# Attention stage: completion semaphores for storing the last head's projected rows from a two-buffer ring, and where the stage waits for those stores

A Trainium2 kernel in raw Bass, reviewed for correctness before it was run.

## The reference

~~~python
import numpy as np
import jax
import jax.numpy as jnp
def _softmax(x, axis=-1):
    return jax.nn.softmax(x, axis=axis)
def _gelu(x):
    return jax.nn.gelu(x, approximate=True)
def _silu(x):
    return jax.nn.silu(x)
def _sigmoid(x):
    return jax.nn.sigmoid(x)
def _layernorm(x, axis=-1, eps=1e-05):
    m = jnp.mean(x, axis=axis, keepdims=True)
    v = jnp.var(x, axis=axis, keepdims=True)
    return (x - m) / jnp.sqrt(v + eps)
def _scatter_add(tgt, idx, src, axis=0):
    return tgt.at[idx].add(src)
def _segment_sum(src, seg, n):
    return jax.ops.segment_sum(src, seg, n)
kernel_name = 'mk_gnn_ffn_d2_gnn_r16_b27157'
def setup_inputs(seed: int=0):
    np.random.seed(seed)
    _w = jnp.asarray
    def _rec_inputs():
        import jax
        import jax.numpy as jnp
        _gk = jax.random.key(seed)
        x = -0.0003019 + 1 * jax.random.normal(jax.random.fold_in(_gk, 1), (1250, 1024), jnp.float32)
        src = jax.random.randint(jax.random.fold_in(_gk, 2), (20000,), 0, 1250, jnp.int32)
        dst = jax.random.randint(jax.random.fold_in(_gk, 3), (20000,), 0, 1250, jnp.int32)
        _o = jnp.argsort(dst, stable=True)
        src = src[_o]
        dst = dst[_o]
        return (x, src, dst)
    x, src, dst = _rec_inputs()
    def _L0_gnn_setup():
        import jax, jax.numpy as jnp
        import numpy as np
        N, IN_FEAT, OUT_FEAT, HEADS, E = (1250, 1024, 256, 4, 20000)
        NEG_SLOPE = 0.2
        key = jax.random.key(seed)
        k1, k2, k3, k4, k5, k6 = jax.random.split(key, 6)
        h = jax.random.normal(k1, (N, IN_FEAT), dtype=jnp.float32)
        src = jax.random.randint(k2, (E,), 0, N, dtype=jnp.int32)
        dst = jax.random.randint(k3, (E,), 0, N, dtype=jnp.int32)
        W = jax.random.normal(k4, (HEADS, IN_FEAT, OUT_FEAT), dtype=jnp.float32) * (1.0 / np.sqrt(IN_FEAT))
        a_l = jax.random.normal(k5, (HEADS, OUT_FEAT), dtype=jnp.float32) * (1.0 / np.sqrt(OUT_FEAT))
        a_r = jax.random.normal(k6, (HEADS, OUT_FEAT), dtype=jnp.float32) * (1.0 / np.sqrt(OUT_FEAT))
        return {'h': h, 'W': W, 'a_l': a_l, 'a_r': a_r, 'src': src, 'dst': dst}
    _L0_gnn_all = _L0_gnn_setup()
    _L0_gnn_in = {k: v for k, v in _L0_gnn_all.items() if k in ('W', 'a_l', 'a_r')}
    del _L0_gnn_all
    def _L0_ffn_setup():
        import jax, jax.numpy as jnp
        import numpy as np
        N_HEADS = 4
        RAILS = 64
        RAIL_W = 16
        MULT = 4
        N_EMBD = RAILS * RAIL_W
        B, T = (4, 128)
        key = jax.random.key(seed)
        k1, k2, k3, k4 = jax.random.split(key, 4)
        x = jax.random.normal(k1, (B, T, N_EMBD), dtype=jnp.float32)
        rail_maker = jax.random.normal(k2, (N_HEADS, RAILS, RAIL_W, RAIL_W), dtype=jnp.float32) * 0.02
        rail_up_proj = jax.random.normal(k3, (N_HEADS, RAILS, RAIL_W * MULT, RAIL_W), dtype=jnp.float32) * 0.02
        w_cproj = jax.random.normal(k4, (N_EMBD, N_EMBD * MULT * N_HEADS), dtype=jnp.float32) * 0.02
        return {'x': x, 'rail_maker': rail_maker, 'rail_up_proj': rail_up_proj, 'w_cproj': w_cproj}
    _L0_ffn_all = _L0_ffn_setup()
    _L0_ffn_in = {k: v for k, v in _L0_ffn_all.items() if k in ('rail_maker', 'rail_up_proj', 'w_cproj')}
    del _L0_ffn_all
    def _L1_gnn_setup():
        import jax, jax.numpy as jnp
        import numpy as np
        N = 1250
        E = 20000
        D_IN = 1024
        D_OUT = 1024
        key = jax.random.key(seed)
        k1, k2, k3, k4 = jax.random.split(key, 4)
        x = jax.random.normal(k1, (N, D_IN), dtype=jnp.float32)
        edge_index = jax.random.randint(k2, (2, E), 0, N, dtype=jnp.int64)
        W = jax.random.normal(k3, (D_OUT, D_IN), dtype=jnp.float32) * (1.0 / np.sqrt(D_IN))
        b = jax.random.normal(k4, (D_OUT,), dtype=jnp.float32) * 0.01
        return {'x': x, 'edge_index': edge_index, 'W': W, 'b': b}
    _L1_gnn_all = _L1_gnn_setup()
    _L1_gnn_in = {k: v for k, v in _L1_gnn_all.items() if k in ('W', 'b')}
    del _L1_gnn_all
    def _L1_ffn_setup():
        import jax, jax.numpy as jnp
        import numpy as np
        HIDDEN = 1024
        INTER = 256
        N_EXPERTS = 8
        def geglu(x, w1, w2, w3):
            return jax.nn.gelu(x @ w1, approximate=False) * (x @ w2) @ w3
        key = jax.random.key(seed)
        ks = jax.random.split(key, 8)
        s = 0.02
        x = jax.random.normal(ks[0], (2, 128, HIDDEN), dtype=jnp.float32)
        w1s = jax.random.normal(ks[1], (HIDDEN, INTER), dtype=jnp.float32) * s
        w2s = jax.random.normal(ks[2], (HIDDEN, INTER), dtype=jnp.float32) * s
        w3s = jax.random.normal(ks[3], (INTER, HIDDEN), dtype=jnp.float32) * s
        W1 = jax.random.normal(ks[4], (N_EXPERTS, HIDDEN, INTER), dtype=jnp.float32) * s
        W2 = jax.random.normal(ks[5], (N_EXPERTS, HIDDEN, INTER), dtype=jnp.float32) * s
        W3 = jax.random.normal(ks[6], (N_EXPERTS, INTER, HIDDEN), dtype=jnp.float32) * s
        Wg = jax.random.normal(ks[7], (HIDDEN, N_EXPERTS), dtype=jnp.float32) * s
        return {'x': x, 'w1s': w1s, 'w2s': w2s, 'w3s': w3s, 'W1': W1, 'W2': W2, 'W3': W3, 'Wg': Wg}
    _L1_ffn_all = _L1_ffn_setup()
    _L1_ffn_in = {k: v for k, v in _L1_ffn_all.items() if k in ('w1s', 'w2s', 'w3s', 'W1', 'W2', 'W3', 'Wg')}
    del _L1_ffn_all
    return {'x': x, 'src': src, 'dst': dst, 'L0_gnn_W': _L0_gnn_in['W'], 'L0_gnn_a_l': _L0_gnn_in['a_l'], 'L0_gnn_a_r': _L0_gnn_in['a_r'], 'L0_ffn_rail_maker': _L0_ffn_in['rail_maker'], 'L0_ffn_rail_up_proj': _L0_ffn_in['rail_up_proj'], 'L0_ffn_w_cproj': _L0_ffn_in['w_cproj'], 'L1_gnn_W': _L1_gnn_in['W'], 'L1_gnn_b': _L1_gnn_in['b'], 'L1_ffn_w1s': _L1_ffn_in['w1s'], 'L1_ffn_w2s': _L1_ffn_in['w2s'], 'L1_ffn_w3s': _L1_ffn_in['w3s'], 'L1_ffn_W1': _L1_ffn_in['W1'], 'L1_ffn_W2': _L1_ffn_in['W2'], 'L1_ffn_W3': _L1_ffn_in['W3'], 'L1_ffn_Wg': _L1_ffn_in['Wg']}
def reference(x, src, dst, L0_gnn_W, L0_gnn_a_l, L0_gnn_a_r, L0_ffn_rail_maker, L0_ffn_rail_up_proj, L0_ffn_w_cproj, L1_gnn_W, L1_gnn_b, L1_ffn_w1s, L1_ffn_w2s, L1_ffn_w3s, L1_ffn_W1, L1_ffn_W2, L1_ffn_W3, L1_ffn_Wg):
    import jax
    import jax.numpy as jnp
    def _L0_gnn_ref(h, W, a_l, a_r, src, dst):
        import jax, jax.numpy as jnp
        import numpy as np
        N, IN_FEAT, OUT_FEAT, HEADS, E = (1250, 1024, 256, 4, 20000)
        NEG_SLOPE = 0.2
        z = jnp.einsum('ni,hif->nhf', h, W)
        el = jnp.einsum('nhf,hf->nh', z, a_l)
        er = jnp.einsum('nhf,hf->nh', z, a_r)
        e = jax.nn.leaky_relu(el[src] + er[dst], NEG_SLOPE)
        m = jax.ops.segment_max(e, dst, num_segments=N)
        ex = jnp.exp(e - m[dst])
        s = jax.ops.segment_sum(ex, dst, num_segments=N)
        alpha = ex / s[dst]
        out = jax.ops.segment_sum(alpha[:, :, None] * z[src], dst, num_segments=N)
        return out.reshape(N, HEADS * OUT_FEAT)
    def _L0_ffn_ref(x, rail_maker, rail_up_proj, w_cproj):
        import jax, jax.numpy as jnp
        import numpy as np
        N_HEADS = 4
        RAILS = 64
        RAIL_W = 16
        MULT = 4
        N_EMBD = RAILS * RAIL_W
        B, T = (4, 128)
        b, t, _ = x.shape
        xr = x.reshape(b, t, RAILS, RAIL_W)
        y = jnp.einsum('btri,hrij->bthrj', xr, rail_maker)
        z = jnp.einsum('bthrj,hrkj->bthrk', y, rail_up_proj)
        h = jax.nn.gelu(z.reshape(b, t, -1), approximate=False)
        out = h @ w_cproj.T
        return out
    def _L1_gnn_ref(x, edge_index, W, b):
        import jax, jax.numpy as jnp
        import numpy as np
        N = 1250
        E = 20000
        D_IN = 1024
        D_OUT = 1024
        num_nodes = x.shape[0]
        self_idx = jnp.arange(num_nodes, dtype=edge_index.dtype)
        ei = jnp.concatenate([edge_index, jnp.stack([self_idx, self_idx], axis=0)], axis=1)
        row, col = (ei[0], ei[1])
        h = jnp.einsum('nd,od->no', x, W) + b
        deg = jnp.zeros((num_nodes,), dtype=h.dtype).at[row].add(1.0)
        deg_inv_sqrt = deg ** (-0.5)
        norm = deg_inv_sqrt[row] * deg_inv_sqrt[col]
        msg = norm[:, None] * h[col]
        out = jax.ops.segment_sum(msg, row, num_segments=num_nodes)
        return out
    def _L1_ffn_ref(x, w1s, w2s, w3s, W1, W2, W3, Wg):
        import jax, jax.numpy as jnp
        import numpy as np
        HIDDEN = 1024
        INTER = 256
        N_EXPERTS = 8
        def geglu(x, w1, w2, w3):
            return jax.nn.gelu(x @ w1, approximate=False) * (x @ w2) @ w3
        B, T, C = x.shape
        xf = x.reshape(-1, C)
        shared = geglu(xf, w1s, w2s, w3s)
        logits = xf @ Wg
        idx = jnp.argmax(logits, axis=-1)
        final = jnp.zeros_like(xf)
        for e in range(N_EXPERTS):
            y = geglu(xf, W1[e], W2[e], W3[e])
            final = final + jnp.where((idx == e)[:, None], y, 0.0)
        return (shared + final).reshape(B, T, C)
    edge_index = jnp.stack([src, dst])
    x = x + _L0_gnn_ref(_layernorm(x, axis=-1), L0_gnn_W, L0_gnn_a_l, L0_gnn_a_r, src, dst)
    x = x + _L0_ffn_ref(_layernorm(x, axis=-1)[None], L0_ffn_rail_maker, L0_ffn_rail_up_proj, L0_ffn_w_cproj)[0]
    x = x + _L1_gnn_ref(_layernorm(x, axis=-1), edge_index, L1_gnn_W, L1_gnn_b)
    x = x + _L1_ffn_ref(_layernorm(x, axis=-1)[None], L1_ffn_w1s, L1_ffn_w2s, L1_ffn_w3s, L1_ffn_W1, L1_ffn_W2, L1_ffn_W3, L1_ffn_Wg)[0]
    return x
_drawn_inputs = setup_inputs
def setup_inputs(seed=0):
    import zlib
    import numpy as np
    out = dict(_drawn_inputs(seed))
    spreads = {}
    factors = {'L0_ffn_rail_maker': 5.476,
     'L0_ffn_rail_up_proj': 5.202,
     'L0_ffn_w_cproj': 5.906,
     'L1_gnn_b': 4.796}
    for name, (base, spread) in spreads.items():
        noise = np.random.default_rng([zlib.crc32(name.encode()), seed]).standard_normal(out[name].shape)
        drawn = base * np.exp(spread * noise) if base else spread * noise
        out[name] = jnp.asarray(drawn.astype(out[name].dtype))
    for name, factor in factors.items():
        out[name] = (out[name] * factor).astype(out[name].dtype)
    return out
~~~

## The kernel before

This version failed with a semaphore race:

~~~text
SemaphoreRace: Activation (I-4273) waits for semaphore $179 att_z_stored >= 32, which can be met by SP (I-4014) (incremented it to 16), SP (I-4015) (incremented it to 32) and also by SP (I-4019) (incremented it to 48), SP (I-4020) (incremented it to 64): on hardware the wait may pass after either.
~~~

Parts that the change does not touch are left out, as marked.

~~~python
from contextlib import ExitStack
import concourse.bass as bass
from concourse import mybir
F32 = mybir.dt.float32
F32R = mybir.dt.float32r
F16 = mybir.dt.float16
I32 = mybir.dt.int32
U16 = mybir.dt.uint16
ALU = mybir.AluOpType
ACT = mybir.ActivationFunctionType
AX = mybir.AxisListType
NODES = 1250
DIM = 1024
EDGES = 20000
HEADS = 4
P = 125
TILES = NODES // P
CHUNKS = EDGES // P
GROUP = 6
GROUPS = (CHUNKS + GROUP - 1) // GROUP
HALF_C = CHUNKS // 2
HEAD_F = DIM // HEADS
KT = DIM // 128
BANK = 512
RAILS = 64
RAIL_W = 16
RAIL_UP = 64
PAIRS = RAILS // 2
EXPERTS = 8
INTER = 256
SLOT = 128
SLOTS = (NODES - EXPERTS) // SLOT + EXPERTS
EXTRAS = SLOTS - EXPERTS
SLOPE = 0.2
EPS = 1e-5
FAR = -1e30
TINY = 2.0 ** -90
EXPONENT = 0x7F800000
INVERT = 0x7F000000
XN_UP = 256.0
W_UP = 13
COMB_UP = 13
HID_UP = 5
H_UP = 14
WIDE = 112
LARGE = 2048
PICKS = 16
GATE_DOWN = 28
PART = KT * INTER
OUT_DOWN = 2.0 ** (GATE_DOWN - 2 * W_UP) / XN_UP
EARLY_F = DIM - HEAD_F
KEPT = TILES - 2
def desk_places():
    a, b, z = NODES, NODES, TILES * (HEAD_F + 1)
    lent = 3 * a + b + 3 * z
    row_a = [0, a, 2 * a, lent + 3 * b]
    row_b = [3 * a] + [lent + k * b for k in range(3)]
    zh = [3 * a + b + k * z for k in range(3)] + [lent + 3 * b + a]
    w_last = lent
    xt = [lent + KT * HEAD_F + k * KT * P for k in range(4)]
    rows = xt[3] + KT * P
    return {"row_a": row_a, "row_b": row_b, "zh": zh, "w": lent - 6 * DIM, "w_last": w_last, "xt": xt, "rows": rows,
            "z": rows + 2 * HEAD_F, "size": lent + 3 * b + a + z}
DESK = desk_places()
class Core:
# ... lines 66 to 68 left out
    def sb(self, name, shape, dt):
        return self.ctx.enter_context(self.nc.sbuf_tensor(f"{self.stage}_{name}", shape, dt))
    def ps(self, name, shape):
        return self.ctx.enter_context(self.nc.psum_tensor(f"{self.stage}_{name}", shape, F32))
    def sem(self, name):
        semaphore = self.nc.alloc_semaphore(f"{self.stage}_{name}")
# ... lines 75 to 84 left out
SPLIT = (("hi", "hi"), ("hi", "lo"), ("lo", "hi"))
def rows_to(queue, to, source, done):
    queue.dma_start(to[0:WIDE], source[0:WIDE]).then_inc(done, 16)
    queue.dma_start(to[WIDE:P], source[WIDE:P]).then_inc(done, 16)
def opening(nc, ident, room, counts, ct, cnt, deg, indeg, X_all, x, w, a_l, a_r, z_d, el, er, src, dst, maker, up, combs, scales, spare, eps, desk, xz_d, z_down):
    OCTETS = RAILS // 8
    LATE = 6
    X = X_all[0:P]
    with ExitStack() as ctx:
# ... lines 94 to 114 left out
        rows = desk[:, DESK["xt"][2]:DESK["xt"][2] + 2 * EARLY_F].rearrange("p (s f) -> p s f", s=2)
        rows_last = desk[:, DESK["rows"]:DESK["rows"] + 2 * HEAD_F].rearrange("p (s f) -> p s f", s=2)
        stat = c.sb("stat", [P, TILES, 2, 6], F32)
        mean_var, std, rstd = c.sb("mean_var", [P, TILES, 2], F32), c.sb("std", [P, TILES], F32), c.sb("rstd", [P, TILES], F32)
# ... lines 119 to 130 left out
        HALVES = (slice(0, BANK), slice(BANK, EARLY_F))
        HEADS_OF = ((0, 1), (2,))
# ... lines 133 to 162 left out
        stat_set, std_set, rstd_set, xn_set = c.sem("stat_set"), c.sem("std_set"), c.sem("rstd_set"), c.sem("xn_set")
        x_turned, z_sum, z_set = c.sem("x_turned"), c.sem("z_sum"), c.sem("z_set")
        z_stored, dots_set = c.sem("z_stored"), c.sem("dots_set")
        deg_set = c.sem("deg_set")
        w_summed, w_tops_set, w_step = c.sem("w_summed"), c.sem("w_tops_set"), c.sem("w_step")
        w_hi_set, w_lo_set, xt_hi_set, xt_lo_set = c.sem("w_hi_set"), c.sem("w_lo_set"), c.sem("xt_hi_set"), c.sem("xt_lo_set")
        eps_set = c.sem("eps_set")
        Z_UP = 14
# ... lines 171 to 176 left out
        with nc.Block() as block:
            @block.sync
            def _(sp):
                def x_load(t):
                    rows_to(sp, X[:, t, :], x[t * P:(t + 1) * P, :], x_in[t])
                sp.dma_start(src_i, src).then_inc(edges_in, 16)
                sp.dma_start(dst_i, dst).then_inc(edges_in, 16)
# ... lines 184 to 195 left out
                for lo, hi, room_of in ((0, 2, spare[0][:, 0:2 * DIM]), (2, KT, desk[:, DESK["w"]:DESK["w"] + 6 * DIM])):
                    sp.dma_start(desk[:, DESK["w_last"] + lo * HEAD_F:DESK["w_last"] + hi * HEAD_F].bitcast(F16).rearrange("p (k n f) -> p k n f", n=2, f=HEAD_F),
                                 room_of.bitcast(F16).rearrange("p (k n f) -> p k n f", n=2, f=DIM)[:, :, :, EARLY_F:DIM]).then_inc(w_packed, 16)
                for t in range(TILES):
# ... lines 200 to 202 left out
                    sp.wait_ge(u_ready, t + 1)
                    rows_to(sp, counts[t * P:(t + 1) * P, :], cnt[:, t, :], u_stored)
                    sp.wait_ge(z_set, 2 * t + 2)
                    rows_to(sp, z_d[t * P:(t + 1) * P, 0:EARLY_F], z[:], z_stored)
                    if t == 2:
                        sp.wait_ge(lo_set, 1)
# ... lines 209 to 213 left out
                sp.wait_ge(u_stored, 32 * TILES)
                sp.wait_ge(z_stored, 32 * TILES)
            @block.gpsimd
            def _(pool):
# ... lines 218 to 248 left out
            def _(dve):
# ... lines 250 to 370 left out
                def dots(t, half):
                    if t == 0:
                        dve.wait_ge(rows_in, 64)
                    if t or half:
                        dve.wait_ge(dots_set, 2 * t + half)
                    dve.wait_ge(z_set, 2 * t + half + 1)
                    for h in HEADS_OF[half]:
                        f = slice(h * HEAD_F, (h + 1) * HEAD_F)
                        for side_of, to in enumerate((el, er)):
                            dot = nc.vector.tensor_tensor_reduce(mixed[:, side_of, h, :], z[:, f], rows[0:P, side_of, f],
# ... lines 381 to 426 left out
            def _(pe):
# ... lines 428 to 447 left out
                def half_z(t, half):
                    pe.wait_ge(xt_lo_set, 2 * t + 2)
                    pe.wait_ge(z_set, 2 * t + half - 1)
                    for k in range(KT):
                        for x_part, w_part in SPLIT:
                            mm = nc.tensor.matmul(ps_z[:, half, 0:HEAD_F * len(HEADS_OF[half])], xt_of[t % 2][x_part][:, k, :],
                                                  wz_of[k][w_part][:, HALVES[half]],
                                                  start=(k == 0 and x_part == w_part), stop=(k == KT - 1 and x_part == "lo"))
                    mm.then_inc(z_sum, 1)
                def first_z():
                    pe.wait_ge(xt_lo_set, 2)
                    for k in range(KT):
# ... lines 460 to 462 left out
                        for half in range(2):
                            for x_part, w_part in SPLIT:
                                mm = nc.tensor.matmul(ps_z[:, half, 0:HEAD_F * len(HEADS_OF[half])], xt_of[0][x_part][:, k, :],
                                                      wz_of[k][w_part][:, HALVES[half]],
                                                      start=(k == 0 and x_part == w_part), stop=(k == KT - 1 and x_part == "lo"))
                            if k == KT - 1:
                                mm.then_inc(z_sum, 1)
                def turn_counts(t):
                    pe.wait_ge(f_ready, t + 1)
# ... lines 472 to 525 left out
            def _(act):
# ... lines 527 to 539 left out
                def x_hi(n):
                    act.wait_ge(x_turned, n + 1)
                    if n >= 2:
                        act.wait_ge(z_sum, 2 * n - 2)
                        act.wait_ge(xt_stored[n % 2], 16 * (n // 2))
                    for h in range(2):
                        nc.scalar.copy(xt_of[n % 2]["hi"][:, 4 * h:4 * h + 4, :],
                                       ps_t[:, h, :].rearrange("p (k f) -> p k f", f=128)[:, :, 0:P]).then_inc(xt_hi_set, 1)
                def z_copy(t, half):
                    act.wait_ge(z_sum, 2 * t + half + 1)
                    if t >= 1:
                        act.wait_ge(z_stored, 32 * t)
                        act.wait_ge(dots_set, 2 * t - 1 + half)
                    nc.scalar.activation(z[:, HALVES[half]], ps_z[:, half, 0:HEAD_F * len(HEADS_OF[half])], ACT.Copy,
                                         scale=z_down[0:P, 0:1]).then_inc(z_set, 1)
                def count_turned(t):
                    act.wait_ge(turned, t + 1)
# ... lines 557 to 600 left out
                        root(2, 3, LATE)
                    if t == 4:
                        root(3, LATE, TILES)
                    z_copy(t, 0)
                    if t == 0:
                        z_copy(t, 1)
                    count_turned(t)
                    if t >= 1:
                        z_copy(t, 1)
                    if t == 1:
                        act.wait_ge(scale_step, 3)
                        nc.scalar.activation(combs["hi"][:].rearrange("p o h f -> p (o h f)"), comb.rearrange("p o f -> p (o f)"),
                                             ACT.Copy, scale=up_scale[:, 0:1].bitcast(F32)).then_inc(hi_set, 1)
def attention(nc, X, ident, ct, cnt, z_d, el, er, deg, dis, stat_parts, spare, mean_var, std, rstd, rstd_up, eps, ps, rows_d, desk, xz_d, z_down):
    HALF_T = TILES // 2
    HALF = HALF_T * P
    ZW = HEAD_F + 1
    DEEP = 4
    TAKE_LAG = 3
    BANKS = 8
    with ExitStack() as ctx:
        c = Core(nc, ctx, "att")
        row_a = [desk[0:P, a:a + NODES] for a in DESK["row_a"]]
        row_b = [desk[0:P, a:a + NODES] for a in DESK["row_b"]]
        zh = [desk[0:P, a:a + TILES * ZW].rearrange("p (t f) -> p t f", f=ZW) for a in DESK["zh"]]
        w_last = desk[:, DESK["w_last"]:DESK["w_last"] + KT * HEAD_F].bitcast(F16).rearrange("p (k n f) -> p k n f", n=2, f=HEAD_F)
        rows_last = desk[0:P, DESK["rows"]:DESK["rows"] + 2 * HEAD_F].rearrange("p (s f) -> p s f", s=2)
        xt = [desk[:, DESK["xt"][k]:DESK["xt"][k] + KT * P] for k in (1, 0, 2, 3)]
        xt_of = [b.bitcast(F16).rearrange("p (n k f) -> p n k f", n=2, k=KT) for b in xt]
        z_last = [desk[0:P, DESK["z"] + k * HEAD_F:DESK["z"] + (k + 1) * HEAD_F] for k in range(2)]
        z_order = [TILES - 1, TILES - 2] + list(range(TILES - 2))
        xt_in = [c.sem(f"xt_in{k}") for k in range(4)]
        z_sum, z_set, z_dots, z_stored = [c.sem(n) for n in ("z_sum", "z_set", "z_dots", "z_stored")]
        max_el, top, peak = [c.sb(n, [P, TILES, HEADS], F32) for n in ("max_el", "top", "peak")]
        el_low = c.sb("el_low", [P, TILES, HEADS], F32)
        cols = c.sb("cols", [P, HEADS, 2, TILES], F32)
        col_a, col_b = [cols[:, :, k].rearrange("p h t -> p t h") for k in range(2)]
        lines, last_lines = c.sb("lines", [2 * (HEADS - 2) * TILES, P], F32), c.sb("last_lines", [2 * TILES, P], F32)
        lines_turned, lines_set, lines_out = c.sem("lines_turned"), c.sem("lines_set"), c.sem("lines_out")
        last_turned, last_set, last_out = c.sem("last_turned"), c.sem("last_set"), c.sem("last_out")
        warm, first_cells = c.sb("warm", [P, 1], F32), c.sb("first_cells", [P, HALF], F32)
        rows_in = [c.sem(f"rows_in{h}") for h in range(HEADS)]
        root = c.sb("root", [P, TILES], F32)
        total, inv = c.sb("total", [P, BANKS], F32), c.sb("inv", [P, BANKS], F32)
        far = c.sb("far", [P, 1], F32)
        z_in = [c.sem(f"z_in{k}") for k in range(HEADS)]
        edgeless, maxed, cols_set = c.sem("edgeless"), c.sem("maxed"), c.sem("cols_set")
        rows_turned, rows_set, far_set = c.sem("rows_turned"), c.sem("rows_set"), c.sem("far_set")
        ones_set, root_set, dis_set = c.sem("ones_set"), c.sem("root_set"), c.sem("dis_set")
        no_edge = [spare[k][0:P, 0:NODES] for k in range(2)]
        junk = [spare[k][0:P, NODES:NODES + NODES // 2].bitcast(mybir.dt.bfloat16) for k in range(2)]
        ps_row = [ps[:, 3 * k:3 * k + 3, :] for k in range(2)]
        ps_z = [ps[0:P, 6 + k, 0:HEAD_F] for k in range(2)]
        dot_junk = [spare[k][0:P, NODES + NODES // 2:NODES + NODES // 2 + HEAD_F // 2].bitcast(mybir.dt.bfloat16) for k in range(2)]
        LAST = HEADS - 1
        SWITCH, LOW_SWITCH = 5 * TILES, 3 * TILES
        LATE_MAX = {2 + 9 * t // 2: t for t in range(TILES)}
        LATE_COLS, LATE_LINES = SWITCH - 6, SWITCH - 4
        ps_line, ps_last = ps[0:2 * (HEADS - 2) * TILES, 6, :], ps[0:2 * TILES, 2, :]
        maxima = [(t, t, 0) for t in range(TILES)] + [(TILES + t, t, h) for t in range(TILES) for h in range(1, LAST)]
        maxima += [(2 * TILES + t, t, LAST) for t in range(TILES)]
        EARLY = LAST * TILES
        FIRST_COLS = TILES + 6
        def used_masks(j):
            if j < TILES:
# ... lines 666 to 678 left out
        def mask(act, m):
            if m >= 2:
                act.wait_ge(maxed, used_masks(m - 2))
            nc.scalar.activation(no_edge[m % 2], cnt[:, m % TILES, :], ACT.Relu, bias=far[:], scale=FAR).then_inc(edgeless, 1)
        DOTS_AT = {2 * i + 3: i for i in range(TILES)}
        Z_COPY_AT = {n if n < TILES else TILES + (n - TILES) // 2: i for n, i in DOTS_AT.items()}
        def last_dots(dve, i):
            dve.wait_ge(z_set, i + 1)
            if i >= 1:
                dve.wait_ge(z_dots, i)
            for k, to in enumerate((el, er)):
                dot = nc.vector.tensor_tensor_reduce(dot_junk[k], z_last[i % 2], rows_last[:, k, :], 1.0, 0.0, ALU.mult, ALU.add,
                                                     to[:, z_order[i], LAST:HEADS])
            dot.then_inc(z_dots, 1)
        def columns_of(dve, lo, hi, done):
            at = (slice(None), slice(None), slice(lo, hi))
            nc.vector.tensor_tensor(top[at], max_el[at], er[at], ALU.add).then_inc(cols_set, 1)
            dve.wait_ge(cols_set, done + 1)
            nc.vector.scalar_tensor_tensor(peak[at], top[at], SLOPE, top[at], ALU.mult, ALU.max).then_inc(cols_set, 1)
            dve.wait_ge(cols_set, done + 2)
            nc.vector.tensor_tensor(col_a[at], er[at], peak[at], ALU.subtract).then_inc(cols_set, 1)
            nc.vector.scalar_tensor_tensor(col_b[at], er[at], SLOPE, peak[at], ALU.mult, ALU.subtract).then_inc(cols_set, 1)
        with nc.Block() as block:
            @block.sync
            def _(sp):
                def xt_load(i):
                    if i >= 4:
                        sp.wait_ge(z_sum, i - 3)
                    sp.dma_start(xt[i % 4], xz_d[z_order[i]]).then_inc(xt_in[i % 4], 16)
                def z_store(i):
                    t = z_order[i]
                    sp.wait_ge(z_set, i + 1)
                    rows_to(sp, z_d[t * P:(t + 1) * P, LAST * HEAD_F:DIM], z_last[i % 2], z_stored)
                def z_load(h):
                    rows_to(sp, zh[h][:, :, 0:HEAD_F], z_d.rearrange("(t p) (h f) -> p h t f", p=P, h=HEADS)[:, h], z_in[h])
                xt_load(2)
                xt_load(3)
                z_load(0)
                for i in range(TILES):
                    if 4 <= i + 4 < TILES:
                        xt_load(i + 4)
                    z_store(i)
                    if i in (4, 8):
                        z_load(i // 4)
            @block.gpsimd
            def _(pool):
                for h in range(LAST):
                    one = nc.gpsimd.memset(zh[h][:, :, HEAD_F:ZW], 1.0)
                one.then_inc(ones_set, 1)
            @block.vector
            def _(dve):
                nc.vector.memset(far[:], -FAR).then_inc(far_set, 1)
                nc.vector.tensor_scalar(el_low[:, :, 0:LAST], el[:, :, 0:LAST], SLOPE, None, ALU.mult)
                for n in range(EARLY):
                    maximum(dve, n)
                    if n == FIRST_COLS:
                        dve.wait_ge(maxed, TILES)
                        columns_of(dve, 0, 1, 0)
                    if n in DOTS_AT:
                        last_dots(dve, DOTS_AT[n])
                dve.wait_ge(z_dots, TILES)
                nc.vector.tensor_scalar(el_low[:, :, LAST:HEADS], el[:, :, LAST:HEADS], SLOPE, None, ALU.mult)
                dve.wait_ge(maxed, EARLY)
                dve.wait_ge(root_set, 1)
                nc.vector.reciprocal(dis[:], root[:]).then_inc(dis_set, 1)
                dve.wait_ge(dis_set, 1)
            @block.scalar
            def _(act):
                def take_rows(n, row, h):
                    act.wait_ge(rows_turned, n + 1)
                    for a, w in ((0, 4), (4, 4), (8, TILES - 8)):
                        cp = nc.scalar.copy(row[h][:, a * P:(a + w) * P], ps_row[n % 2][0:P, a // 4, 0:w * P])
                    cp.then_inc(rows_set, 1)
                def z_copy(i):
                    act.wait_ge(z_sum, i + 1)
                    if i >= 2:
                        act.wait_ge(z_dots, i - 1)
                        act.wait_ge(z_stored, 32 * (i - 1))
                    nc.scalar.activation(z_last[i % 2], ps_z[i % 2], ACT.Copy, scale=z_down[0:P, 0:1]).then_inc(z_set, 1)
                nc.scalar.activation(root[:], deg[:], ACT.Sqrt, bias=1.0).then_inc(root_set, 1)
                act.wait_ge(far_set, 1)
                mask(act, 0)
                take_rows(0, row_a, 0)
                for m in range(1, 2 * TILES):
                    mask(act, m)
                    if m in Z_COPY_AT:
                        z_copy(Z_COPY_AT[m])
                    if m in (1, 2):
                        take_rows(m, row_a, m)
                    if m == TILES + 6:
                        take_rows(3, row_a, 0)
                    if m == TILES + 7:
                        take_rows(4, row_b, 0)
                take_rows(5, row_a, LAST)
                nc.scalar.activation(warm[:], far[:], ACT.Exp, scale=-1.0)
            @block.tensor
            def _(pe):
                def spread(n, col, h):
                    if n >= 2:
                        pe.wait_ge(rows_set, n - 1)
                    for t in range(TILES):
                        mm = nc.tensor.transpose(ps_row[n % 2][:, t // 4, (t % 4) * P:(t % 4 + 1) * P],
                                                 col[:, t, h:h + 1].broadcast_to((P, 128)), ident[0:P, 0:P])
                    mm.then_inc(rows_turned, 1)
                def last_z(i):
                    if i >= 2:
                        pe.wait_ge(xt_in[i % 4], 16 * ((i + 2) // 4))
                        pe.wait_ge(z_set, i - 1)
                    for k in range(KT):
                        for x_part, w_part in SPLIT:
                            mm = nc.tensor.matmul(ps_z[i % 2], xt_of[i % 4][:, x_part == "lo", k, :], w_last[:, k, w_part == "lo", :],
                                                  start=(k == 0 and x_part == w_part), stop=(k == KT - 1 and x_part == "lo"))
                    mm.then_inc(z_sum, 1)
                spread(0, el, 0)
                spread(1, el, 1)
# ... lines 794 to 799 left out
                spread(4, col_b, 0)
                pe.wait_ge(z_dots, TILES)
                spread(5, el, LAST)
        cells = cnt[:].rearrange("p t d -> p (t d)").bitcast(F32)
        rows_of = [row_b[h] for h in (LAST - 1, LAST)]
        sums_of = zh[LAST].rearrange("p t f -> p (t f)")
        pieces = [[rows_of[0][:, k * HALF:(k + 1) * HALF] for k in range(2)] + [first_cells[:], spare[1][0:P, NODES:NODES + HALF]]
                  + [rows_of[1][:, k * HALF:(k + 1) * HALF] for k in range(2)] + [sums_of[:, k * HALF:(k + 1) * HALF] for k in range(DEEP)],
# ... lines 808 to 814 left out
        def wt(m):
            return pieces[m >= SWITCH][6 + m % DEEP]
        low_set, arg_set, exp_set, wt_set = c.sem("low_set"), c.sem("arg_set"), c.sem("exp_set"), c.sem("wt_set")
        used, taken, inv_step = c.sem("wt_used"), c.sem("att_taken"), c.sem("inv_step")
        parts_set, layer_set, std_set, rstd_set = c.sem("parts_set"), c.sem("layer_set"), c.sem("std_set"), c.sem("rstd_set")
        xn = [spare[1][0:P, k * DIM:(k + 1) * DIM] for k in range(2)]
        xn_set = c.sem("xn_set")
        ps_o = ps[0:P]
        body = [(h, half, s) for h in range(HEADS) for half in range(2) for s in range(TILES)]
        STEPS = len(body)
        def bank(g, d):
            return (g * HALF_T + d) % BANKS
        with nc.Block() as block:
            @block.sync
            def _(sp):
                sp.wait_ge(lines_set, 1)
                sp.dma_start(rows_d[2 * TILES:2 * LAST * TILES], lines[:]).then_inc(lines_out, 16)
                sp.wait_ge(lines_out, 16)
                by_row = rows_d.rearrange("(h k t) p -> h k (t p)", h=HEADS, k=2)
                def rows_back(h):
                    sp.dma_start(row_a[h], by_row[h, 0].partition_broadcast(P)).then_inc(rows_in[h], 16)
                    if h == LAST - 1:
                        sp.wait_ge(arg_set, LOW_SWITCH)
                    if h == LAST:
                        sp.wait_ge(used, SWITCH)
                    sp.dma_start(row_b[h], by_row[h, 1].partition_broadcast(P)).then_inc(rows_in[h], 16)
                for h in range(1, LAST):
                    rows_back(h)
                sp.wait_ge(last_set, 1)
                sp.dma_start(rows_d[2 * LAST * TILES:2 * HEADS * TILES], last_lines[:]).then_inc(last_out, 16)
                sp.wait_ge(last_out, 16)
                rows_back(LAST)
                sp.wait_ge(z_stored, 32 * TILES)
                rows_to(sp, zh[LAST][:, :, 0:HEAD_F], z_d.rearrange("(t p) (h f) -> p h t f", p=P, h=HEADS)[:, LAST], z_in[LAST])
            @block.gpsimd
            def _(pool):
                pool.wait_ge(used, SWITCH)
                nc.gpsimd.memset(zh[LAST][:, :, HEAD_F:ZW], 1.0).then_inc(ones_set, 1)
            @block.vector
            def _(dve):
                def argument(m):
                    h, half, s = body[m]
                    if h >= 1 and half == 0 and s == 0:
                        dve.wait_ge(rows_in[h], 32)
                    dve.wait_ge(low_set, m + 1)
                    if m >= 2:
                        dve.wait_ge(exp_set, m - 1)
                    nc.vector.scalar_tensor_tensor(arg(m), row_a[h][:, half * HALF:(half + 1) * HALF],
                                                   el[:, s, h:h + 1], low(m), ALU.add, ALU.max).then_inc(arg_set, 1)
                def weigh(m):
                    h, half, s = body[m]
                    if m >= DEEP:
                        dve.wait_ge(used, m - DEEP + 1)
                    dve.wait_ge(exp_set, m + 1)
                    nc.vector.scalar_tensor_tensor(wt(m), wexp(m), 1.0,
                                                   ct[:, s, half * HALF:(half + 1) * HALF], ALU.min, ALU.mult).then_inc(wt_set, 1)
                def take(g):
                    h, half = g // 2, g % 2
                    dve.wait_ge(used, (g + 1) * TILES)
                    a = bank(g, 0)
                    runs = [(a, min(HALF_T, BANKS - a))]
                    if runs[0][1] < HALF_T:
                        runs.append((0, HALF_T - runs[0][1]))
                    for b, w in runs:
                        ins = nc.vector.tensor_scalar(total[:, b:b + w], ps_o[:, b:b + w, HEAD_F], 1e-30, None, ALU.max)
                    ins.then_inc(inv_step, 1)
                    dve.wait_ge(inv_step, 2 * g + 1)
# ... lines 882 to 885 left out
                    for d in range(HALF_T):
                        b = bank(g, d)
                        to = X[:, half * HALF_T + d, h * HEAD_F:(h + 1) * HEAD_F]
                        nc.vector.scalar_tensor_tensor(to, ps_o[:, b, 0:HEAD_F], inv[:, b:b + 1], to,
                                                       ALU.mult, ALU.add).then_inc(taken, 1)
                def pair_stats(g, d):
# ... lines 892 to 895 left out
                for m in range(STEPS + 1):
# ... lines 897 to 900 left out
                    if m == 2:
                        columns_of(dve, 1, LAST, 4)
                    if m in LATE_MAX:
                        maximum(dve, EARLY + LATE_MAX[m])
                    if m == LATE_COLS:
                        dve.wait_ge(maxed, HEADS * TILES)
                        columns_of(dve, LAST, HEADS, 8)
                    if m > TILES and (m - TAKE_LAG) % TILES == 0:
                        g = (m - TAKE_LAG) // TILES - 1
# ... lines 910 to 957 left out
            def _(pe):
                pe.wait_ge(ones_set, 1)
                for m, (h, half, s) in enumerate(body):
# ... lines 961 to 963 left out
                    if m == 3:
                        pe.wait_ge(cols_set, 8)
                        nc.tensor.transpose(ps_line[:, 0:P], cols[:, 1:LAST].rearrange("p h k t -> p (h k t)"),
                                            ident[0:P, 0:P]).then_inc(lines_turned, 1)
                    if m == LATE_LINES:
                        pe.wait_ge(cols_set, 12)
                        pe.wait_ge(taken, 4 * HALF_T)
                        nc.tensor.transpose(ps_last[:, 0:P], cols[:, LAST].rearrange("p k t -> p (k t)"), ident[0:P, 0:P]).then_inc(last_turned, 1)
                    if m == SWITCH:
                        pe.wait_ge(last_set, 1)
                    if m == LAST * 2 * TILES:
                        pe.wait_ge(ones_set, 2)
                    if m == TILES:
# ... lines 977 to 985 left out
def rails(nc, X, mean_var, rstd, rstd_up, ident, combs, scales, cproj, stat_parts, w_land, row, next_scales, w_next, bias, std, eps, rooms, xt_d, ps):
    W = 2 * P
    K4 = HEADS
    OCTETS = RAILS // 8
    HALF_T = TILES // 2
    WN = HALF_T * P
    UNITS = PAIRS // 2
    STAGES = 5
    PIECES = (slice(0, W), slice(W, WN))
    SOURCE_A = ("a11", "a11", "a21", "a11", "a22", "a11", "a12")
    SOURCE_W = ("b11", "b22", "b12", "b11", "b11", "b22", "b21")
    SCALE = (0, 1, 1, 1, 2, 1, 2)
    BLOCK = {"a11": (0, 0), "a12": (1, 0), "a21": (0, 1), "a22": (1, 1)}
    AT = {"b11": (0, 0), "b12": (0, 1), "b21": (1, 0), "b22": (1, 1)}
    HIDDEN = {1: "a12", 4: "a21", 5: "a11", 6: "a22"}
    PARTS = ((0, 0, 2), (2, 4, 5), (0, 2, 4))
    TOP = {"b12": 0, "b11": 1, "b22": 2, "b21": 3}
    END = UNITS - 1
    END_A = ("a21", "a22", "a21", "a22", "a11", "a12", "a11", "a12")
    END_W = ("b12", "b11", "b22", "b21", "b22", "b21", "b12", "b11")
    END_AT = {"b12": (0, 1), "b11": (1, 1), "b22": (0, 0), "b21": (1, 0)}
    END_SCALE = (0, 0, 1, 1, 1, 1, 0, 0)
    A_TURN = (0, 1, 0, 1, 2, 3, 2, 3)
    W_TURN = (0, 1, 2, 3, 2, 3, 4, 5)
    with ExitStack() as ctx:
# ... lines 1011 to 1075 left out
        with nc.Block() as block:
# ... lines 1077 to 1327 left out
            def _(dve):
# ... lines 1329 to 1331 left out
                def attention_out():
                    sums = ps[0:P, 3:8, :]
                    nc.vector.tensor_scalar(total[:], sums[:, :, HEAD_F], 1e-30, None, ALU.max).then_inc(inv_step, 1)
                    dve.wait_ge(inv_step, 1)
                    nc.vector.reciprocal(inv[:], total[:]).then_inc(inv_step, 1)
                    dve.wait_ge(inv_step, 2)
                    for d in range(HALF_T):
                        to = X[:, HALF_T + d, (HEADS - 1) * HEAD_F:HEADS * HEAD_F]
                        nc.vector.scalar_tensor_tensor(to, sums[:, d, 0:HEAD_F], inv[:, d:d + 1], to, ALU.mult, ALU.add).then_inc(taken, 1)
                def late_stats():
                    dve.wait_ge(taken, HALF_T)
# ... lines 1343 to 1743 left out
def graph_layer(nc, X, mean_var, rstd, ident, w_land, w_part, row, scales, counts, dis, indeg, combs, stat_parts, std, eps,
                own, own_scales, Wg, w1s, w2s, w3s, routed, split_two, split_d, spare):
    RING = 3
    LANDS, HIGHS = 3, 3
    PARTS = 2 * EXPERTS
    OWN_AT = 15
    HALF_T = TILES // 2
    ORDER = list(range(HALF_T, TILES)) + list(range(HALF_T))
    with ExitStack() as ctx:
# ... lines 1753 to 1779 left out
        SHARED = ("w1", "wg", "w2", "w3")
# ... lines 1781 to 1804 left out
        late_layer, late_std, late_rstd = c.sem("late_layer"), c.sem("late_std"), c.sem("late_rstd")
        z_sum, mixed_set, h_hi_set, h_lo_set = c.sem("z_sum"), c.sem("mixed_set"), c.sem("h_hi_set"), c.sem("h_lo_set")
        own_set, c_hi_set = c.sem("own_set"), c.sem("c_hi_set")
        iotas, ones_set, upper_set, flag_set = c.sem("iotas"), c.sem("ones_set"), c.sem("upper_set"), c.sem("flag_set")
# ... lines 1809 to 1818 left out
        with nc.Block() as block:
# ... lines 1820 to 1880 left out
            def _(act):
# ... lines 1882 to 1897 left out
                def shared_load():
                    act.wait_ge(z_sum, 2 * TILES)
                    for n, w in (("w1", w1s), ("wg", Wg), ("w2", w2s), ("w3", w3s)):
                        act.dma_start(shared[n], w.rearrange("(k p) f -> p k f", p=128)).then_inc(shared_in[n], 16)
# ... lines 1902 to 1908 left out
                def x_hi(t):
                    act.wait_ge(turned, t + 1)
                    if t >= 2:
                        act.wait_ge(z_sum, 2 * t - 2)
                    for a in range(2):
                        cp_ = nc.scalar.copy(xt[t % 2]["hi"][:, 4 * a:4 * a + 4, :], ps_x[a][:, :, 0:P])
# ... lines 1915 to 1955 left out
            def _(dve):
# ... lines 1957 to 2073 left out
                for t in range(TILES):
# ... lines 2075 to 2079 left out
                    for half in range(2):
                        cols = slice(half * BANK, (half + 1) * BANK)
                        part_scales(2 * t + half)
                        dve.wait_ge(z_sum, 2 * t + half + 1)
                        if t >= 1:
                            dve.wait_ge(h_lo_set, 2 * t + half - 1)
# ... lines 2086 to 2134 left out
            def _(pe):
# ... lines 2136 to 2144 left out
                for t in range(TILES):
# ... lines 2146 to 2148 left out
                    for half in range(2):
# ... lines 2150 to 2154 left out
                        for k in range(KT):
                            for n, (l, r) in enumerate(SPLIT):
                                mm = nc.tensor.matmul(ps_z[t % 3][:, cols], xt[t % 2][l][:, k, :], w_part[r][:, k, cols],
                                                      start=(k == 0 and n == 0), stop=(k == KT - 1 and n == 2))
                        mm.then_inc(z_sum, 1)
                        if t == 0 and half == 1:
                            pe.wait_ge(upper_set, 1)
# ... lines 2162 to 2207 left out
def experts(nc, X_all, mean_var, rstd, std, eps, stat_parts, ident, own_w1g, own_w2, own_w3, up_room, w3_room, own_scales, split_two, split_d, W3, xn_d, out):
    TE = [P, TILES, EXPERTS]
    FRESH = 3
    UPS, DOWNS = 7, 5
    XN = 4
    XG = 3
    X = X_all[0:P]
    with ExitStack() as ctx:
# ... lines 2216 to 2293 left out
        UNITS = TILES + SLOTS
# ... lines 2295 to 2298 left out
        with nc.Block() as block:
            @block.sync
            def _(sp):
# ... lines 2302 to 2333 left out
                for t in range(TILES):
                    sp.wait_ge(xn_set, t + 1)
                    rows_to(sp, xn_d[t * P:(t + 1) * P, :], xn[t % XN][:], xn_stored[t % XN])
                    if t % 2 and t // 2 < FRESH:
                        load_up(t // 2)
# ... lines 2339 to 2391 left out
            def _(act):
# ... lines 2393 to 2421 left out
                def store(t):
                    act.wait_ge(y_taken, 2 * t + 2)
                    rows_to(act, out[t * P:(t + 1) * P, :], X[:, t, :], xs_stored[t])
                x_copy(0)
                act.wait_ge(last_layer, 1)
# ... lines 2427 to 2726 left out
def program(nc, out, x, src, dst, W0, a_l, a_r, maker, up, cproj, W1g, b1g, w1s, w2s, w3s, W1, W2, W3, Wg):
    Core.spent.clear()
    def scratch(name, shape, dt=F32):
        return nc.dram_tensor(name, shape, dt, kind="Internal").ap()
    counts = scratch("counts", (NODES, NODES), U16)
    z_d = scratch("z_d", (NODES, DIM))
    xn_d = scratch("xn_d", (NODES, DIM))
    xz_d = scratch("xz_d", (KEPT, 128, KT * P))
# ... lines 2735 to 2737 left out
    with ExitStack() as ctx:
        keep = Core(nc, ctx, "keep")
        X_all = keep.sb("X", [128, TILES, DIM], F32)
        X = X_all[0:P]
# ... lines 2742 to 2767 left out
        with ExitStack() as counting:
# ... lines 2769 to 2772 left out
            z_down = c.sb("z_down", [128, 1], F32)
            opening(nc, ident, room, counts, ct, cnt, deg, indeg, X_all, x, W0, a_l, a_r, z_d, el, er, src, dst, maker, up, combs, scales, spare, eps, desk, xz_d, z_down)
            wide = ctx.enter_context(ExitStack())
            ps = Core(nc, wide, "wide").ps("ps", [128, 8, BANK])
            attention(nc, X, ident, ct, cnt, z_d, el, er, deg, dis, stat_parts, spare, mean_var, std, rstd, rstd_up, eps, ps, rows_d, desk, xz_d, z_down)
        recycle(nc)
        c = Core(nc, early, "carried")
# ... lines 2780 to 2791 left out
def kernel(x, src, dst, L0_gnn_W, L0_gnn_a_l, L0_gnn_a_r, L0_ffn_rail_maker, L0_ffn_rail_up_proj, L0_ffn_w_cproj,
# ... lines 2793 to 2814 left out
    args = {name: nc.dram_tensor(name, a.shape, mybir.dt.from_np(a.dtype), kind="ExternalInput").ap()
            for name, a in laid.items()}
    out = nc.dram_tensor("out", (NODES, DIM), F32, kind="ExternalOutput").ap()
# ... lines 2818 to 2821 left out
~~~

## The change

The attention stage computes the last head's projection tile by tile, copies it into two alternating `z_last` buffers, takes two dot products from each and stores it to `z_d`. The change gives each buffer its own store semaphore, so that a copy into a buffer waits only for the stores that read that buffer. The wait for all the stores moves from the second block's load of the last head to the end of the first block's SP program. The later load and every later use of the buffers' space then start with all stores landed.

~~~diff
--- before.py
+++ after.py
@@ -629,9 +629,9 @@
         xt_of = [b.bitcast(F16).rearrange("p (n k f) -> p n k f", n=2, k=KT) for b in xt]
         z_last = [desk[0:P, DESK["z"] + k * HEAD_F:DESK["z"] + (k + 1) * HEAD_F] for k in range(2)]
         z_order = [TILES - 1, TILES - 2] + list(range(TILES - 2))
         xt_in = [c.sem(f"xt_in{k}") for k in range(4)]
-        z_sum, z_set, z_dots, z_stored = [c.sem(n) for n in ("z_sum", "z_set", "z_dots", "z_stored")]
+        z_sum, z_set, z_dots, z_stored = c.sem("z_sum"), c.sem("z_set"), c.sem("z_dots"), [c.sem(f"z_stored{k}") for k in range(2)]
         max_el, top, peak = [c.sb(n, [P, TILES, HEADS], F32) for n in ("max_el", "top", "peak")]
         el_low = c.sb("el_low", [P, TILES, HEADS], F32)
         cols = c.sb("cols", [P, HEADS, 2, TILES], F32)
         col_a, col_b = [cols[:, :, k].rearrange("p h t -> p t h") for k in range(2)]
@@ -707,9 +707,9 @@
                     sp.dma_start(xt[i % 4], xz_d[z_order[i]]).then_inc(xt_in[i % 4], 16)
                 def z_store(i):
                     t = z_order[i]
                     sp.wait_ge(z_set, i + 1)
-                    rows_to(sp, z_d[t * P:(t + 1) * P, LAST * HEAD_F:DIM], z_last[i % 2], z_stored)
+                    rows_to(sp, z_d[t * P:(t + 1) * P, LAST * HEAD_F:DIM], z_last[i % 2], z_stored[i % 2])
                 def z_load(h):
                     rows_to(sp, zh[h][:, :, 0:HEAD_F], z_d.rearrange("(t p) (h f) -> p h t f", p=P, h=HEADS)[:, h], z_in[h])
                 xt_load(2)
                 xt_load(3)
@@ -719,8 +719,10 @@
                         xt_load(i + 4)
                     z_store(i)
                     if i in (4, 8):
                         z_load(i // 4)
+                for k in range(2):
+                    sp.wait_ge(z_stored[k], 16 * TILES)
             @block.gpsimd
             def _(pool):
                 for h in range(LAST):
                     one = nc.gpsimd.memset(zh[h][:, :, HEAD_F:ZW], 1.0)
@@ -752,9 +754,9 @@
                 def z_copy(i):
                     act.wait_ge(z_sum, i + 1)
                     if i >= 2:
                         act.wait_ge(z_dots, i - 1)
-                        act.wait_ge(z_stored, 32 * (i - 1))
+                        act.wait_ge(z_stored[i % 2], 32 * (i // 2))
                     nc.scalar.activation(z_last[i % 2], ps_z[i % 2], ACT.Copy, scale=z_down[0:P, 0:1]).then_inc(z_set, 1)
                 nc.scalar.activation(root[:], deg[:], ACT.Sqrt, bias=1.0).then_inc(root_set, 1)
                 act.wait_ge(far_set, 1)
                 mask(act, 0)
@@ -843,9 +845,8 @@
                 sp.wait_ge(last_set, 1)
                 sp.dma_start(rows_d[2 * LAST * TILES:2 * HEADS * TILES], last_lines[:]).then_inc(last_out, 16)
                 sp.wait_ge(last_out, 16)
                 rows_back(LAST)
-                sp.wait_ge(z_stored, 32 * TILES)
                 rows_to(sp, zh[LAST][:, :, 0:HEAD_F], z_d.rearrange("(t p) (h f) -> p h t f", p=P, h=HEADS)[:, LAST], z_in[LAST])
             @block.gpsimd
             def _(pool):
                 pool.wait_ge(used, SWITCH)
~~~

## The check

The check is the build for the chip, then a run in the instruction-level simulator with its race detector on. The run must end, and the outputs must be finite and agree with the reference within bounds. The ways it can end:

A. it passes
B. a data race: two accesses to the same memory (SBUF, PSUM or DRAM) that nothing orders, a PSUM bank conflict among them
C. a semaphore race: a wait that different increments can meet, or an increment or clear that is not ordered with a wait and can change what the wait sees
D. deadlock or hang: instructions wait on each other for ever, whether the build finds the cycle, the simulator stops, or the run times out
E. NaN or inf turns up in an output or on the way
F. wrong values: finite, but they differ from the reference by more than the check allows
G. a read of memory that was never written or still holds another tile's data, or an access out of bounds
H. the build refuses the kernel: no space, an operand or instruction that the hardware rules do not allow, or a check of the builder such as low-precision accumulation
I. the chip stops the program with an error

## The review, before the run

**Store semaphores.** The old wait failed because stores 0 and 1 could be in flight together on one counter. The Trainium skill's "DMA: Bandwidth & Descriptors" asks for one semaphore per in-flight slot for this reason. `rows_to` issues two DMAs of 16, so each store adds 32 to `z_stored[i % 2]`.

ACT waits `z_stored[i % 2] >= 32 * (i // 2)`:
- i=2 needs 32 on semaphore 0, which is store 0.
- i=3 needs 32 on semaphore 1, which is store 1.
- i=8 needs 128 on semaphore 0, from stores 0, 2, 4 and 6.
- i=9 needs 128 on semaphore 1, from stores 1, 3, 5 and 7.

The next store on the same semaphore is store i. It sits behind `sp.wait_ge(z_set, i + 1)`, which `z_copy(i)` raises only after this wait. No later increment can meet the wait.

**Final wait.** Each parity has five stores, so 5 × 32 = 160 = `16 * TILES`. Only the full set reaches it. Semaphore use grows by one; `att_z_stored` was $179 and about 35 allocations are visible after it, so 256 is not near.

**Removed wait.** The load of `z_d` head 3 into `zh[LAST]` is later on SP than the new waits, so the DRAM read follows the writes. The new place also protects SBUF. `zh[LAST]` covers desk columns 17710–20280 and `z_last` covers 19270–19782. Block two's `wt` buffers lie in `sums_of`, so DVE overwrites `z_last` there. With SP waiting before the block ends, no store still reads it. This relies on the block end joining the engines, as the opening's closing `sp.wait_ge(z_stored, 32 * TILES)` already does.

**Deadlock.** `z_copy(i)` needs store i-2. SP reaches that store after `xt_load(i+2)`, which needs `z_sum >= i-1`, met by `last_z(i-2)`. `Z_COPY_AT` puts the ten copies at masks 3, 5, 7, 9 and 10–15, all within `range(1, 2 * TILES)`. `z_dots >= i-1` is met by `last_dots(i-2)` at maximum 2i-1. No cycle appears, and the set of stores each copy depends on is the same as before.

**`xt` ring.** The PE waits are 16 for i=2..5 and 32 for i=6..9, matching one and two loads per slot. The reload for i waits `z_sum >= i-3`, so `last_z(i-4)` has passed its own wait. Every load is awaited by PE before `spread(5, el, LAST)`. ACT's write of `row_a[3]` (16460–17710), which overlaps the `xt` slots, follows `rows_turned`.

**PSUM.** `ps_z` uses banks 6 and 7, and PE reuse waits `z_set >= i-1`. `ps_row` uses banks 0–5. `ps_last` in bank 2 waits `taken >= 20` before use and `last_set` before m=50.

**DRAM overlap.** `z_load(0..2)` reads columns 0–767 while `z_store` writes 768–1023, so the bytes are disjoint.

**Second-block loads.** `row_b[2]` waits `arg_set >= 30`. `row_b[3]` and `zh[LAST]` come after `used >= 50`. The `rows_in` and `z_in` semaphores serve one load pair each.

**Numerics.** No arithmetic, shape or layout changes. `z_order`, the store's row slice and the scaled copy are untouched.

**Least trusted place.** `junk[1]` and `pieces[0][3]` are the same bytes, `spare[1]` columns 1250–1875. A late `maximum` in block two that wrote `junk[1]` could race ACT's read of `arg`. The body of `maximum` is not shown. Allocating `first_cells` separately, in place of the matching part of `spare[0]`, suggests that late maxima use only `junk[0]`. The other risk is a fault that the earlier stop hid.

Chances: A 72%, B 9%, C 7%, D 3%, E 1%, F 4%, G 2%, H 1%, I 1%.

Forecast: A

## The result

The version passed the check. It also gave the right result on a Trainium2 chip.

## Why

**What the earlier run shows.** The version before stopped with a semaphore race on `att_z_stored >= 32`. The message says two SP increments to 32 meet it, and so do two later ones to 48 and 64. That is the pattern of `z_copy(2)`: it waited for store 0 while store 1 might already be in flight on the same counter. Store 1 needs only `z_set >= 2`, which `z_copy(1)` raises earlier. The change touches only this semaphore and the place of its last wait, and the check then passes.

**Why the split removes the race.** Store i adds 2 × 16 = 32 to `z_stored[i % 2]`. ACT waits with `act.wait_ge(z_stored[i % 2], 32 * (i // 2))`, so i=2 needs store 0, i=3 needs store 1, and i=9 needs 128 from stores 1, 3, 5 and 7. Store i itself is the next to raise that counter. It sits behind `sp.wait_ge(z_set, i + 1)`, and `z_copy(i)` raises `z_set` to i+1 only after its wait has passed. Thus when ACT waits, every increment issued on that counter belongs to the stores it needs.

**A slip in the count.** Keeping `32 * (i - 1)` on the split counters would ask for 64 on counter 1 at i=3, where store 1 gives only 32. ACT would stop at that wait, ahead of its own activation. SP would stop at `sp.wait_ge(z_set, i + 1)` in `z_store(3)`, ahead of the DMAs that give the missing 32. Each would wait for the other (not run). Likewise `32 * TILES` per counter in the closing loop asks for 320, while five stores give 160 (not run).

**The moved wait.** After its loop SP waits `sp.wait_ge(z_stored[k], 16 * TILES)`, which is 160 and needs all five stores of each parity. Two later uses depend on it. The load of the last head reads `z_d` columns that the stores write, and it follows on SP. Also, `zh[LAST]` covers desk columns 17710–20280 and `z_last` covers 19270–19782. The early weights `wt(m)` lie in `sums_of`, which is `zh[LAST]` seen flat. Pieces 2 and 3, at 18960–19585 and 19585–20210, overlap `z_last`.

With the wait inside the first block, the last stores have finished reading before DVE writes weights there, provided the block end joins the engines. The old place, late in the second block's SP program, did not order those stores before the first weights. Whether the detector would have reported that is not run, because the earlier version stopped sooner.

**No cycle among the copies.** `z_copy(i)` needs store i−2. For i up to 7 SP issues it after `xt_load(i+2)`, which waits `z_sum >= i - 1`, given by `last_z(i-2)`; for i=8 and i=9 no load is left to issue. The copy also needs `last_dots(i-2)`, which follows maximum 2i−1. For the last copy, i=9 at mask 15, that is maximum 17, entry t=3, h=2 of `maxima`, which needs mask 13. That mask is earlier on ACT.

**What stays open.** The pass shows that this run of the whole met the check. No run isolates the split from the moved wait, so the share of each is read from the code. The body of `maximum` and most of `used_masks` are among the lines left out, so the orders inside them rest on the pass alone.

## On a chip

The Trainium skill's "DMA: Bandwidth & Descriptors" says a completion count is made up of separate increments per engine, so a shared counter can reach its value before the right data has landed. The code's one counter per buffer, with store i held back by the wait on `z_set`, removes that case for the waits on these stores, and the chip run gave the right result, though one right run does not by itself prove the absence of races.

## The review in hindsight

The forecast was right. The deciding step was "The next store on the same semaphore is store i", together with the wait on `z_set` that holds that store back until `z_copy(i)` has passed its own wait. The overlap of `z_last` with the `wt` pieces also gave the moved wait its real reason.

Two sentences are loose. The first is "the set of stores each copy depends on is the same as before". The old wait at i=3 asked for stores 0 and 1, while the new one asks for store 1 only. It holds over ACT's program as a whole, because `z_copy(2)` has already waited for store 0, but the sentence does not say so. The second is "SP reaches that store after `xt_load(i+2)`", which holds for i up to 7, since `xt_load(9)` is the last load.

The place named as least trusted, `junk[1]` against `pieces[0][3]`, did not fail.

## What to carry to other kernels

When one counter serves a ring of two buffers, list which DMAs can be in flight at each wait; if a later one can raise the same counter, give each buffer its own, as the DMA page of the Trainium skill asks. After such a split, recount every threshold per buffer and check that the next increment on that counter lies behind the waiter. If a completion wait is moved, look for every later use of both ends of the transfer, the source buffer's reused bytes included.
